# A change to a kernel

A Trainium2 kernel in raw Bass. Each change is traced through the code before it is run; then its result is given, and at the end why.

## The inputs

From the reference program:

~~~python
kernel_name = 'mk_flamingo_gated_d1_seqx_r4_d0d2cd'
~~~

The reference program's inputs, by name, type and shape:

~~~text
x: float32 [4, 512, 512]
ctx_512: float32 [4, 512, 128]
g_xattn: float32 [1]
g_ffn: float32 [1]
L0_xattn_W: float32 [1, 256]
L0_xattn_b: float32 [1]
L0_ffn_gate_w: float32 [16, 512]
L0_ffn_gate_up_packed: int32 [16, 64, 768]
L0_ffn_gate_up_scales: float32 [16, 4, 768]
L0_ffn_down_packed: int32 [16, 48, 512]
L0_ffn_down_scales: float32 [16, 3, 512]
L0_ffn_shared_gate_up_packed: int32 [64, 768]
L0_ffn_shared_gate_up_scales: float32 [4, 768]
L0_ffn_shared_down_packed: int32 [48, 512]
L0_ffn_shared_down_scales: float32 [3, 512]
~~~

## The kernel

This version passes the check below. Parts that the changes do not touch are left out, as marked.

~~~python
import math
from contextlib import ExitStack
import concourse.bass as bass
from concourse import mybir
F32, F16 = mybir.dt.float32, mybir.dt.float16
I32, U16 = mybir.dt.int32, mybir.dt.uint16
ALU = mybir.AluOpType
ACT = mybir.ActivationFunctionType
AX = mybir.AxisListType.X
P = 128
LN_EPS = 1e-5
P_ASEM = 0.6
TOP_K = 4
NIB = 8
NIB_HALF = NIB // 2
X_SCALE = 2.0 ** 4
W_SCALE = 2.0 ** 8
R_SCALE = 2.0 ** 6
CODE_SCALE = 2.0 ** 14
SPLITTER = 2.0 ** 15 + 1
def gated_xattn_moe(nc, x, ctx_512, g_xattn, g_ffn, xattn_w, xattn_b, gate_w, gu_packed, gu_scales,
                    dn_packed, dn_scales, sh_gu_packed, sh_gu_scales, sh_dn_packed, sh_dn_scales, out):
    B, S, H = x.shape
    D = ctx_512.shape[2]
    E = gu_packed.shape[0]
    GU = gu_packed.shape[2]
    I = GU // 2
    NT = B * S // P
    TB = S // P
    HC = H // P
    IC = I // P
    GR = H // NIB
    G_GU = gu_scales.shape[1]
    RG = P // NIB
    NE = E + 1
    T = B * S
    ROW = H + E
    KMAX = T // P
    SLOTS = T * TOP_K // P + E
    DUMP = T
# ... lines 41 to 44 left out
    gu_s_dram = nc.dram_tensor("gu_scale_halves", (2, NE, G_GU, GU), F16, kind="Internal").ap()
    rows_dram = nc.dram_tensor("token_rows", (T + P, ROW), F32, kind="Internal").ap()
    dn_s_dram = nc.dram_tensor("dn_scale_halves", (2, NE, IC, H), F16, kind="Internal").ap()
    with ExitStack() as ctx:
        def sb(name, shape, dt):
            return ctx.enter_context(nc.sbuf_tensor(name, shape, dt))
        def psum(name, shape, dt):
            return ctx.enter_context(nc.psum_tensor(name, shape, dt))
        def sem(name):
            return ctx.enter_context(nc.semaphore(name))
        X = sb("X", [P, NT, H], F32)
        xT = sb("xT", [P, NT, 2, HC, P], F16)
        wgu = sb("wgu", [P, 2, 2, HC, GU], F16)
        wdn = sb("wdn", [P, 2, 2, IC, H], F16)
        gu_raw = sb("gu_raw", [P, 2, GU], I32)
        dn_raw = sb("dn_raw", [P, 2, IC, H], I32)
        gu_sc = sb("gu_sc", [P, 2, 2, GU], F16)
        dn_sc = sb("dn_sc", [P, 2, 2, IC, H], F16)
        gu_half = sb("gu_half", [P, GU], U16)
        dq_sign = sb("dq_sign", [P, GU], U16)
        dq_mag = sb("dq_mag", [P, GU], U16)
        dq_code = sb("dq_code", [P, GU], F16)
        dn_bits = sb("dn_bits", [P, H], I32)
        dn_code = sb("dn_code", [P, H], F16)
        dn_shift = sb("dn_shift", [P, 1], I32)
# ... lines 70 to 113 left out
        tick = sb("tick", [P, 1], F32)
        pool_tick = sb("pool_tick", [P, 1], F32)
        cw = sb("cw", [P, NT, E], F32)
        shared_w = sb("shared_w", [P, 1], F32)
# ... lines 118 to 133 left out
        at = [2 * ROW]
        def in_room_b(shape, dt):
            n = math.prod(shape[1:])
            piece = room_b[:, at[0]:at[0] + n]
            at[0] += n
            assert at[0] <= B * S
            if dt != F32:
                piece = piece.bitcast(dt)
            return piece.rearrange("p (a b) -> p a b", a=shape[1]) if len(shape) == 3 else piece
# ... lines 143 to 160 left out
        tiles_f = sb("tiles_f", [P, E], F32)
# ... lines 162 to 165 left out
        parts_i = sb("parts_i", [P, E], I32)
        later_i = sb("later_i", [P, E], I32)
# ... lines 168 to 173 left out
        wslot = sb("wslot", [P, 2, E], F32)
# ... lines 175 to 192 left out
        ld_w = [sem("ld_w0"), sem("ld_w1")]
# ... lines 194 to 212 left out
        gwT_ready = sem("gwT_ready")
        lg_ps_ready = sem("lg_ps_ready")
        lgh_ready = sem("lgh_ready")
        lsub_ready = sem("lsub_ready")
        exp_ready = sem("exp_ready")
        half_ready = sem("half_ready")
        dq_ready = sem("dq_ready")
        gu_done = sem("gu_done")
        sg_done = sem("sg_done")
        act_done = sem("act_done")
        ah_done = sem("ah_done")
        al_done = sem("al_done")
        at_done = sem("at_done")
        aT_done = sem("aT_done")
        y_done = sem("y_done")
        acc_done = sem("acc_done")
        vs = sem("vector_step")
        dqs = sem("dequant_step")
        st_out = sem("st_out")
        st_rows = [sem("st_rows0"), sem("st_rows1")]
# ... lines 233 to 242 left out
        xTs_done = sem("xTs_done")
        wslot_done = sem("wslot_done")
        yev_done = sem("yev_done")
        added = sem("added")
# ... lines 247 to 249 left out
        def tile_order_h(ap):
            return ap.rearrange("p (c f r) -> p r f c", f=2, r=GR)
        def natural_h(ap):
            return ap.rearrange("p (r f c) -> p r f c", f=2, c=HC)
        def tile_order_i(ap):
            return ap.rearrange("p (t j r) -> p t r j", j=NIB, r=RG)
        def natural_i(ap):
            return ap.rearrange("p (t r j) -> p t r j", j=NIB, r=RG)
        def load_expert(sp, gp, dp, buf, n):
            for f in range(2):
                rows = slice(f * GR, (f + 1) * GR)
                sp.dma_start(gu_raw[rows, buf, :], gp).then_inc(ld_w[buf], 16)
                for hl in range(2):
                    for g in range(G_GU):
                        r0 = f * GR + g * RG
                        sp.dma_start(gu_sc[r0:r0 + RG, buf, hl, :],
                                     gu_s_dram[hl, n, g].unsqueeze(0).broadcast_to([RG, GU])).then_inc(ld_w[buf], 16)
            for j in range(NIB):
                sp.dma_start(dn_raw[j * RG:(j + 1) * RG, buf, :, :],
                             dp.rearrange("(t r) n -> r t n", r=RG)).then_inc(ld_w[buf], 16)
            for hl in range(2):
                sp.dma_start(dn_sc[:, buf, hl, :, :],
                             dn_s_dram[hl, n].unsqueeze(0).broadcast_to([P, IC, H])).then_inc(ld_w[buf], 16)
        LOADS = 2 * (1 + 2 * G_GU) + NIB + 2
        def loaded(n):
            return 16 * LOADS * (n // 2 + 1)
        POOL_CONST = 16
        SPLIT_STEPS = 10
        @block.sync
        def _(sp):
# ... lines 280 to 294 left out
            for hl in range(2):
                sp.dma_start(gu_s_dram[hl].rearrange("e g n -> (e g) n"), sc_h[:, hl, :]).then_inc(st_sc, 16)
                sp.dma_start(dn_s_dram[hl].rearrange("e g n -> (e g) n"), sd_h[:, hl, :]).then_inc(st_sc, 16)
            sp.wait_ge(st_sc, 64)
            load_expert(sp, sh_gu_packed, sh_dn_packed, 0, 0)
# ... lines 300 to 312 left out
            sp.dma_start(rows_dram[0:T, H:ROW].rearrange("(i p) e -> p i e", p=P), cw[:, :, :])\
                .then_inc(st_cw, 16)
            sp.wait_ge(dq_ready, 1)
            load_expert(sp, gu_packed[1], dn_packed[1], 0, 2)
            for b in range(B):
                sp.wait_ge(acc_done, (b + 1) * TB)
                sp.dma_start(out_t[b], X[:, b * TB:(b + 1) * TB, :]).then_inc(st_out, 16)
            sp.wait_ge(dq_ready, 2)
            load_expert(sp, gu_packed[2], dn_packed[2], 1, 3)
            with sp.Fori(1, E // 2 - 1) as h:
                sp.wait_ge(dq_ready, 2 * h + 1)
                load_expert(sp, gu_packed[2 * h + 1], dn_packed[2 * h + 1], 0, 2 * h + 2)
                sp.wait_ge(dq_ready, 2 * h + 2)
                load_expert(sp, gu_packed[2 * h + 2], dn_packed[2 * h + 2], 1, 2 * h + 3)
            sp.wait_ge(dq_ready, E - 1)
            load_expert(sp, gu_packed[E - 1], dn_packed[E - 1], 0, E)
            sp.wait_ge(st_out, 16 * (B + 1))
        @block.gpsimd
        def _(pool):
# ... lines 332 to 334 left out
            nc.gpsimd.memset(mhalf[:, :], -0.5).then_inc(pool_const, 1)
            nc.gpsimd.iota(dn_shift[:, :], [[0, 1]], base=P - 1, channel_multiplier=-1).then_inc(pool_const, 1)
            nc.gpsimd.memset(zeros[:, :], 0.0).then_inc(pool_const, 1)
            nc.gpsimd.memset(tri[:, :], 1.0).then_inc(pool_const, 1)
# ... lines 339 to 350 left out
            for n in range(2 * B):
                pool.wait_ge(ve_ready, n + 1)
                k = 0 if n < B else 1
                cols = slice((n % B) * TB, (n % B + 1) * TB)
                nc.gpsimd.tensor_tensor(rstd[:, k, cols], veps[:, k, cols], mhalf[:, cols], ALU.pow).then_inc(rstd_ready, 1)
            pool.wait_ge(rows_zero, 16)
            for b in range(2):
# ... lines 358 to 361 left out
            def hold_wait():
                nc.gpsimd.tensor_tensor(pool_tick[:, :], ones[:, 0:1], ones[:, 0:1], ALU.mult)
            def gather(s, b):
                col = pool.value_load(slot_i[0:1, 1, bass.ds(s, 1)], min_val=0, max_val=E * KMAX)
                if not isinstance(s, int) or s >= 2:
                    pool.wait_ge(tx_done, s - 1)
                    pool.wait_ge(wslot_done, s - 1)
                pool.wait_ge(route_ready, 1)
                nc.gpsimd.tensor_copy(idx_g[:, b:b + 1], tok[:, bass.ds(col, 1)]).then_inc(idx_g_ready, 1)
                pool.wait_ge(idx_g_ready, s + 1)
                hold_wait()
                nc.gpsimd.indirect_dma_start(xg[:, b, :], None, rows_dram[:, :],
                                             bass.IndirectOffsetOnAxis(idx_g[:, b:b + 1], 0)).then_inc(xg_ld[b], 16)
            def add(s, b):
                col = pool.value_load(slot_i[0:1, 1, bass.ds(s, 1)], min_val=0, max_val=E * KMAX)
                pool.wait_ge(yev_done, s + 1)
                if not isinstance(s, int) or s >= 1:
                    pool.wait_ge(added, 16 * s)
                pool.wait_ge(st_out, 16 * (B + 1))
                nc.gpsimd.tensor_copy(idx_s[:, b:b + 1], tok[:, bass.ds(col, 1)]).then_inc(idx_s_ready, 1)
                pool.wait_ge(idx_s_ready, s + 1)
                hold_wait()
                nc.gpsimd.indirect_dma_start(out[:, :], bass.IndirectOffsetOnAxis(idx_s[:, b:b + 1], 0), y_sb[:, b, :],
                                             None, compute_op=ALU.add).then_inc(added, 16)
            for s in range(4):
                gather(s, s % 2)
# ... lines 388 to 395 left out
        def _(a):
# ... lines 397 to 401 left out
            for hl in range(2):
                a.wait_ge(gwT_ps_ready, hl + 1)
                nc.scalar.activation(gwT[:, :, hl * E:(hl + 1) * E],
                                     tp_ps[hl][:, 0:HC * E // 2].bitcast(F16).rearrange("p (c e) -> p c e", e=E),
# ... lines 406 to 413 left out
            def split_x(i):
                a.wait_ge(xn_ready, i + 1)
                if i >= 2:
                    a.wait_ge(xT_ps_ready, i - 1)
                    a.wait_ge(st_rows[i % 2], 16 * (i // 2))
                nc.scalar.activation(tile_order_h(xhl[:, i % 2, 0, :]), natural_h(xn[:, i % 2, :]),
                                     ACT.Copy).then_inc(xh_ready, 1)
            def copy_xT(i):
                a.wait_ge(xT_ps_ready, i + 1)
                nc.scalar.activation(xT[:, i].rearrange("p a c t -> p (a c t)"), tp_ps[i % 2][:, :].bitcast(F16),
                                     ACT.Copy).then_inc(xT_ready, 1)
# ... lines 425 to 429 left out
            def route():
                a.wait_ge(lg_ps_ready, NT)
                nc.scalar.activation(lgh[:, :, :], lg_ps[:, :].rearrange("p (t k e) -> p t k e", k=2, e=E)[:, :, 1, :],
                                     ACT.Copy).then_inc(lgh_ready, 1)
                a.wait_ge(lsub_ready, 1)
                nc.scalar.activation(r_exp[:, :, :], lg[:, :, :], ACT.Exp).then_inc(exp_ready, 1)
            def activate(s, b):
                a.wait_ge(gu_done, s + 1)
                if not isinstance(s, int) or s >= 2:
                    a.wait_ge(act_done, s - 1)
                nc.scalar.activation(sg[:, b, :], g_ps[b][:, 0:I], ACT.Silu,
                                     scale=1.0 / (X_SCALE * W_SCALE)).then_inc(sg_done, 1)
                a.wait_ge(act_done, s + 1)
                if not isinstance(s, int) or s >= 2:
                    a.wait_ge(at_done, s - 1)
                nc.scalar.activation(tile_order_i(acth[:, b, 0, :]), natural_i(act[:, b, :]), ACT.Copy).then_inc(ah_done, 1)
            def copy_aT(s, b):
                a.wait_ge(at_done, s + 1)
                if not isinstance(s, int) or s >= 2:
                    a.wait_ge(y_done, s - 1)
                nc.scalar.activation(aT[:, b].rearrange("p a c t -> p (a c t)"), at_ps, ACT.Copy).then_inc(aT_done, 1)
            def take_rows(r, b):
                a.wait_ge(xg_ld[b], 8 * (r - b) + 16)
                if not isinstance(r, int) or r >= 2:
                    a.wait_ge(act_done, NT + r - 1)
                nc.scalar.activation(wslot[:, b, :], xg[:, b, H:ROW], ACT.Copy).then_inc(wslot_done, 1)
                a.wait_ge(tx_done, r + 1)
                if not isinstance(r, int) or r >= 2:
                    a.wait_ge(gu_done, NT + r - 1)
                nc.scalar.activation(xTs[:, b, :], xT_ps, ACT.Copy).then_inc(xTs_done, 1)
            def take_y(r, b):
                a.wait_ge(y_done, NT + r + 1)
                if not isinstance(r, int) or r >= 2:
                    a.wait_ge(added, 16 * (r - 1))
                nc.scalar.activation(y_sb[:, b, :], y_ps[b][:, :], ACT.Copy, scale=1.0 / W_SCALE).then_inc(yev_done, 1)
# ... lines 465 to 473 left out
            inner = a.value_load(pairs_i[0:1, 0:1], min_val=E // 2 - 2, max_val=SLOTS // 2 - 2)
            def slot(r, b, rows=True):
                copy_aT(r + (NT - 1), 1 - b)
                if rows:
                    take_rows(r + 1, 1 - b)
                activate(NT + r, b)
                if not isinstance(r, int) or r >= 1:
                    take_y(r - 1, 1 - b)
# ... lines 482 to 491 left out
        def _(v):
            count = [0]
            def step(ins, wait=True):
                count[0] += 1
                ins.then_inc(vs, 1)
                if wait:
                    v.wait_ge(vs, count[0])
            v.wait_ge(ld_sc, 64)
# ... lines 500 to 516 left out
            v.wait_ge(tg_ready, 1)
            step(nc.vector.tensor_scalar(tg[:, 2:3], tg[:, 0:1], P_ASEM, None, ALU.mult), wait=False)
            step(nc.vector.tensor_scalar(tg[:, 3:4], tg[:, 0:1], 1.0 - P_ASEM, None, ALU.mult))
            def norm_stats(st, agg, k, b):
                for i in range(b * TB, (b + 1) * TB):
                    step(nc.vector.bn_stats(st[:, i, :], X[:, i, :]))
                    step(nc.vector.bn_aggr(agg[:, i, :], st[:, i, :]))
                nc.vector.tensor_scalar(veps[:, k, b * TB:(b + 1) * TB], agg[:, b * TB:(b + 1) * TB, 1], LN_EPS, None,
                                        ALU.add).then_inc(ve_ready, 1)
            for b in range(B):
                v.wait_ge(ld_x[b], 16)
                norm_stats(stats, mv, 0, b)
            v.wait_ge(si_ps_ready, 1)
            nc.vector.tensor_scalar(si[:, :], si_ps[:, 0:NT], bias[:, 0:1], None, ALU.add).then_inc(si_ready, 1)
            v.wait_ge(rstd_ready, B)
            step(nc.vector.tensor_scalar(lnA[:, :], rstd[:, 0, :], tg[:, 3:4], None, ALU.mult))
            step(nc.vector.tensor_tensor(lnB[:, :], lnA[:, :], mv[:, :, 0], ALU.mult))
            step(nc.vector.tensor_scalar(lnB[:, :], lnB[:, :], -1.0, None, ALU.mult), wait=False)
            step(nc.vector.tensor_scalar(lnA[:, :], lnA[:, :], 1.0, None, ALU.add))
            for b in range(B):
                for i in range(b * TB, (b + 1) * TB):
# ... lines 538 to 540 left out
                    nc.vector.scalar_tensor_tensor(X[:, i, :], sig[:, i % 2, :], tg[:, 2:3], xmix[:, i % 2, :],
                                                   ALU.mult, ALU.add).then_inc(x1_ready, 1)
                    v.wait_ge(x1_ready, i + 1)
                norm_stats(stats2, mv2, 1, b)
# ... lines 545 to 556 left out
            def route():
# ... lines 558 to 561 left out
                for i in range(NT):
                    step(nc.vector.max(top8[:, i, :], lg[:, i, :]), wait=(i == NT - 1))
                kth = top8[:, :, TOP_K - 1:TOP_K].broadcast_to([P, NT, E])
                step(nc.vector.tensor_tensor(r_gt[:, :, :], lg[:, :, :], kth, ALU.is_gt), wait=False)
                step(nc.vector.tensor_tensor(r_eq[:, :, :], lg[:, :, :], kth, ALU.is_equal))
                nc.vector.tensor_tensor(lg[:, :, :], lg[:, :, :], top8[:, :, 0:1].broadcast_to([P, NT, E]),
                                        ALU.subtract).then_inc(lsub_ready, 1)
                step(nc.vector.tensor_reduce(r_need[:, :], r_gt[:, :, :], AX, ALU.add), wait=False)
                step(nc.vector.memset(r_keep[:, :, :], 1.0))
                step(nc.vector.memset(r_keep[:, :, 0:1], 0.0))
# ... lines 572 to 587 left out
            def ranks():
# ... lines 589 to 594 left out
                step(nc.vector.tensor_tensor(ranki.rearrange("p (e i) -> p e i", i=NT), rank,
                                             rt_ps[:, 0:NT * E].rearrange("p (i e) -> p e i", e=E), ALU.add))
                step(nc.vector.tensor_scalar(rankm, ranki, 7, None, ALU.logical_shift_right))
                step(nc.vector.tensor_copy(rank_k[:, :], rankm))
                step(nc.vector.tensor_scalar(ranki, ranki, P - 1, None, ALU.bitwise_and))
                step(nc.vector.scalar_tensor_tensor(rank_q[:, :, :], ranki.rearrange("p (e i) -> p e i", i=NT), 1.0,
                                                    r_gt[:, :, :].rearrange("p i e -> p e i"), ALU.add, ALU.mult))
                cells = values.rearrange("p (g k) -> p g k", k=KMAX)
                step(nc.vector.tensor_tensor(cells, rank_k[:, :].unsqueeze(2).broadcast_to([P, E * NT, KMAX]),
# ... lines 604 to 607 left out
            def tables():
                step(nc.vector.tensor_scalar(tiles_i[:, :], r_run[:, :, NT - 1], float(P - 1), None, ALU.add))
                step(nc.vector.tensor_scalar(tiles_i[:, :], tiles_i[:, :], 7, None, ALU.logical_shift_right))
                step(nc.vector.tensor_scalar(tiles_f[:, :], tiles_i[:, :], 1.0, None, ALU.max))
                step(nc.vector.tensor_tensor_scan(cum_f[:, :], ones[:, 0:E], tiles_f[:, :], 0.0, ALU.mult, ALU.add))
                step(nc.vector.tensor_copy(odd_i[:, :], cum_f[:, E - 1:E]))
                step(nc.vector.tensor_scalar(odd_i[:, :], odd_i[:, :], 1, None, ALU.bitwise_and))
                step(nc.vector.tensor_copy(odd_f[:, :], odd_i[:, :]))
                for t in (tiles_f, cum_f):
                    step(nc.vector.tensor_tensor(t[:, E - 1:E], t[:, E - 1:E], odd_f[:, :], ALU.add))
                step(nc.vector.tensor_copy(tiles_i[:, :], tiles_f[:, :]), wait=False)
                step(nc.vector.tensor_tensor(first_i[:, :], cum_f[:, :], tiles_f[:, :], ALU.subtract), wait=False)
                step(nc.vector.tensor_scalar(pairs_i[:, :], cum_f[:, E - 1:E], 0.5, -2.0, ALU.mult, ALU.add), wait=False)
                step(nc.vector.tensor_scalar(parts_i[:, :], tiles_f[:, :], float(PARTS), -1.0, ALU.min, ALU.mult))
                step(nc.vector.tensor_scalar(later_i[:, :], parts_i[:, :], -1.0, -1.0, ALU.mult, ALU.add), wait=False)
                step(nc.vector.tensor_scalar(parts_i[:, :], parts_i[:, :], float(PARTS + 1), None, ALU.add))
                by_expert = [P, SLOTS, E]
                step(nc.vector.tensor_tensor(slot_ge, iota_s[:, :].unsqueeze(2).broadcast_to(by_expert),
                                             cum_f[:, :].unsqueeze(1).broadcast_to(by_expert), ALU.is_ge))
                step(nc.vector.tensor_tensor(slot_nt, slot_ge, tiles_f[:, :].unsqueeze(1).broadcast_to(by_expert), ALU.mult))
                for k, t in enumerate((slot_ge, slot_nt)):
                    step(nc.vector.tensor_reduce(slot_f[:, k, :], t, AX, ALU.add))
                step(nc.vector.tensor_copy(slot_i[:, 0, :], slot_f[:, 0, :]), wait=False)
                step(nc.vector.scalar_tensor_tensor(slot_f[:, 1, :], slot_f[:, 0, :], float(KMAX), slot_f[:, 1, :],
                                                    ALU.mult, ALU.subtract))
                step(nc.vector.tensor_tensor(slot_i[:, 1, :], slot_f[:, 1, :], iota_s[:, :], ALU.add))
            def mark_places(e):
                if e >= 2:
                    v.wait_ge(list_ready, e - 1)
                nc.vector.tensor_tensor(onehot[:, e % 2], rank_q[:, e, :].unsqueeze(2).broadcast_to([P, NT, P]),
                                        iota_q[:, :].unsqueeze(1).broadcast_to([P, NT, P]),
                                        ALU.is_equal).then_inc(onehot_ready, 1)
            def lists():
                v.wait_ge(list_ready, E)
                ps = rt_ps[:, 0:E * KMAX]
                step(nc.vector.tensor_scalar(tok0, ps, 0.0, None, ALU.is_equal))
                step(nc.vector.scalar_tensor_tensor(tokf, tok0, dump_row[:, 0:1], ps, ALU.mult, ALU.add))
                step(nc.vector.tensor_scalar(tok[:, 0:E * KMAX], tokf, -1.0, None, ALU.add))
                step(nc.vector.tensor_scalar(tok[:, E * KMAX:], dump_row[:, :], -1.0, None, ALU.add))
                nc.vector.memset(tick[:, 0:1], 0.0).then_inc(route_ready, 1)
            PARTS = HC
            COLS = IC * H // PARTS
            STEPS = 12
            N_STEPS = 2 + PARTS * STEPS
            def dequant(n, buf, k):
                done = n * N_STEPS + 2 + k * STEPS
                c = HC - 1 - k
                at = [0]
                def link(ins, wait=True):
                    at[0] += 1
                    ins.then_inc(dqs, 1)
                    if wait:
                        v.wait_ge(dqs, done + at[0])
                cols = slice(k * COLS, (k + 1) * COLS) if isinstance(k, int) else bass.ds(k * COLS, COLS)
                raw = dn_raw[:, buf].rearrange("p t n -> p (t n)")[:, cols]
                v.wait_ge(dqs, done)
                link(nc.vector.tensor_scalar(dq_sign[:, :], gu_half[:, :], 0x8000, None, ALU.bitwise_and), wait=False)
                link(nc.vector.tensor_scalar(dq_mag[:, :], gu_half[:, :], 3, 0x0E00, ALU.logical_shift_right,
                                             ALU.bitwise_and), wait=False)
                link(nc.vector.tensor_scalar(dn_bits[:, 0:COLS], raw, dn_shift[:, 0:1], None,
                                             ALU.logical_shift_left))
                link(nc.vector.tensor_tensor(dq_mag[:, :], dq_mag[:, :], dq_sign[:, :], ALU.bitwise_or), wait=False)
                link(nc.vector.tensor_scalar(dn_bits[:, 0:COLS], dn_bits[:, 0:COLS], 3, 0x8E000000 - (1 << 32),
                                             ALU.arith_shift_right, ALU.bitwise_and))
                link(nc.vector.tensor_scalar(dq_code[:, :], dq_mag[:, :].bitcast(F16), CODE_SCALE, None, ALU.mult),
                     wait=False)
                link(nc.vector.tensor_scalar(dn_code[:, 0:COLS],
                                             dn_bits[:, 0:COLS].bitcast(F16).rearrange("p (n f) -> p n f", f=2)[:, :, 1],
                                             CODE_SCALE, None, ALU.mult))
                link(nc.vector.tensor_scalar(gu_half[:, :], gu_half[:, :], 4, None, ALU.logical_shift_left), wait=False)
                for hl in range(2):
                    link(nc.vector.tensor_tensor(wgu[:, buf, hl, c, :], dq_code[:, :], gu_sc[:, buf, hl, :], ALU.mult),
                         wait=False)
                for hl in range(2):
                    link(nc.vector.tensor_tensor(wdn[:, buf, hl].rearrange("p t n -> p (t n)")[:, cols],
                                                 dn_code[:, 0:COLS],
                                                 dn_sc[:, buf, hl].rearrange("p t n -> p (t n)")[:, cols], ALU.mult),
                         wait=False)
                assert at[0] == STEPS
            def start_dequant(n, buf):
                if not isinstance(n, int) or n:
                    v.wait_ge(dqs, n * N_STEPS)
                v.wait_ge(ld_w[buf], loaded(n))
                words = gu_raw[:, buf, :].bitcast(U16).rearrange("p (n f) -> p n f", f=2)
                for f in range(2):
                    rows = slice(f * GR, (f + 1) * GR)
                    nc.vector.tensor_copy(gu_half[rows, :], words[rows, :, f]).then_inc(dqs, 1)
            def end_dequant(n):
                v.wait_ge(dqs, (n + 1) * N_STEPS)
                nc.vector.memset(tick[:, 0:1], 0.0).then_inc(dq_ready, 1)
            start_dequant(0, 0)
            for k in range(PARTS):
                dequant(0, 0, k)
            end_dequant(0)
            def slot(s, b, weight, y_tile=None):
                if not isinstance(s, int) or s >= 2:
                    v.wait_ge(at_done, s - 1)
                v.wait_ge(sg_done, s + 1)
                if y_tile is None:
                    v.wait_ge(wslot_done, s + 1 - NT)
                nc.vector.scalar_tensor_tensor(act[:, b, :], gu_ps[:, 2 + b, 0:I], weight, sg[:, b, :], ALU.mult,
                                               ALU.mult).then_inc(act_done, 1)
                v.wait_ge(ah_done, s + 1)
                nc.vector.tensor_tensor(tile_order_i(acth[:, b, 1, :]), natural_i(act[:, b, :]),
                                        tile_order_i(acth[:, b, 0, :]), ALU.subtract).then_inc(al_done, 1)
            def add_y(i):
                v.wait_ge(y_done, i + 1)
                nc.vector.scalar_tensor_tensor(X[:, i, :], y_ps[i % 2][:, :], 1.0 / W_SCALE, X[:, i, :], ALU.mult,
                                               ALU.add).then_inc(acc_done, 1)
            def part_1(k):
                if k == 0:
                    v.wait_ge(list_ready, E)
                    start_dequant(1, 1)
                dequant(1, 1, k)
            work = {0: [route], 2: [ranks, tables], NT - 4: [lists]}
            for e in range(E):
                work.setdefault(3 + e // 2, []).append(lambda e=e: mark_places(e))
            for k in range(PARTS):
                work.setdefault(NT - PARTS + k, []).append(lambda k=k: part_1(k))
            for i in range(NT):
                slot(i, i % 2, shared_w[:, 0:1], y_tile=i)
                if i:
                    add_y(i - 1)
                for w in work.get(i, []):
                    w()
            end_dequant(1)
            def routed_slot(r, e):
                b = r % 2
                slot(r + NT, b, wslot[:, b, bass.ds(e, 1)])
            def expert(e, buf_next, add_last=False):
                at_e = bass.ds(e, 1)
                first = v.value_load(first_i[0:1, at_e], min_val=0, max_val=SLOTS)
                tiles = v.value_load(tiles_i[0:1, at_e], min_val=1, max_val=KMAX + 1)
                n = e + 2
                routed_slot(first, e)
                if add_last:
                    add_y(NT - 1)
                if buf_next is None:
                    with v.If(tiles > 1):
                        with v.Fori(1, tiles) as k:
                            routed_slot(first + k, e)
                    return
                parts = v.value_load(parts_i[0:1, at_e], min_val=1, max_val=PARTS)
                v.wait_ge(y_done, first + NT)
                start_dequant(n, buf_next)
                with v.Fori(0, parts) as k:
                    dequant(n, buf_next, k)
                later = v.value_load(later_i[0:1, at_e], min_val=0, max_val=PARTS - 1)
                with v.If(later > 0):
                    with v.Fori(0, later) as k:
                        routed_slot(first + k + 1, e)
                        dequant(n, buf_next, nc.s_assert_within(parts + k, 1, PARTS - 1,
                                                                   skip_runtime_bounds_check_because='later = PARTS - parts'))
                end_dequant(n)
                with v.If(tiles > PARTS):
                    with v.Fori(PARTS, tiles) as k:
                        routed_slot(first + k, e)
            v.wait_ge(route_ready, 1)
            expert(0, 0, add_last=True)
            expert(1, 1)
            with v.Fori(1, E // 2 - 1) as h:
                expert(2 * h, 0)
                expert(2 * h + 1, 1)
            expert(E - 2, 0)
            expert(E - 1, None)
        @block.tensor
        def _(pe):
# ... lines 775 to 799 left out
            def transpose_x(i):
                pe.wait_ge(xl_ready, i + 1)
                if i >= 2:
                    pe.wait_ge(xT_ready, i - 1)
                dst = tp_ps[i % 2][:, :].bitcast(F16)
                for k in range(2 * HC):
                    mm = nc.tensor.transpose(dst[:, k * P:(k + 1) * P], xhl[:, i % 2].rearrange("p a h -> p (a h)")[:, k * P:(k + 1) * P],
                                             id16[:, :])
                mm.then_inc(xT_ps_ready, 1)
            def route(i):
                pe.wait_ge(xT_ready, i + 1)
                for k in range(2 * HC):
                    mm = nc.tensor.matmul(lg_ps[:, i * 2 * E:(i + 1) * 2 * E], xT[:, i, k // HC, k % HC, :], gwT[:, k % HC, :],
                                          start=(k == 0), stop=(k == 2 * HC - 1))
                mm.then_inc(lg_ps_ready, 1)
# ... lines 815 to 819 left out
            def gate_up(s, b, x, w, half):
                if half == 0 and (not isinstance(s, int) or s >= 2):
                    pe.wait_ge(act_done, s - 1)
                for c in range(half * HC // 2, (half + 1) * HC // 2):
                    for xp, wp in ((0, 0), (0, 1), (1, 0)):
                        for ps, col in ((g_ps, 0), (u_ps, I)):
                            mm = nc.tensor.matmul(ps[b][:, 0:I], x(xp * HC + c), wgu[:, w, wp, c, col:col + I],
                                                  start=(c == 0 and xp == 0 and wp == 0),
                                                  stop=(c == HC - 1 and xp == 1), skip_group_check=True)
                if half == 1:
                    mm.then_inc(gu_done, 1)
            def transpose_act(s, b):
                pe.wait_ge(ah_done, s + 1)
                pe.wait_ge(al_done, s + 1)
                if not isinstance(s, int) or s >= 1:
                    pe.wait_ge(aT_done, s)
                for hl in range(2):
                    for t in range(IC):
                        k = hl * IC + t
                        mm = nc.tensor.transpose(at_ps[:, k * P:(k + 1) * P], acth[:, b, hl, t * P:(t + 1) * P], id16[:, :])
                mm.then_inc(at_done, 1)
            def down(s, b, w, routed):
                pe.wait_ge(aT_done, s + 1)
                if isinstance(s, int) and 2 <= s < NT + 2:
                    pe.wait_ge(acc_done, s - 1)
                elif not isinstance(s, int) or s >= 2:
                    pe.wait_ge(yev_done, s - 1 - NT)
                n = 0
                for t in range(IC):
                    for ap, wp in ((0, 0), (0, 1), (1, 0)):
                        mm = nc.tensor.matmul(y_ps[b][:, :], aT[:, b, ap, t, :], wdn[:, w, wp, t, :],
                                              start=(n == 0), stop=(n == 3 * IC - 1))
                        n += 1
                mm.then_inc(y_done, 1)
            def transpose_rows(r, b):
                pe.wait_ge(xg_ld[b], 8 * (r - b) + 16)
                if not isinstance(r, int) or r >= 1:
                    pe.wait_ge(xTs_done, r)
                halves = xg[:, b, 0:H].bitcast(F16)
                for k in range(2 * HC):
                    mm = nc.tensor.transpose(xT_ps[:, k * P:(k + 1) * P], halves[:, k * P:(k + 1) * P], id16[:, :])
                mm.then_inc(tx_done, 1)
            def count():
                pe.wait_ge(sel_ready, 1)
                nc.tensor.matmul(rt_ps[:, 0:NT * E], tri[:, :], sel16[:, :], start=True, stop=True)
                nc.tensor.matmul(rt_ps[:, NT * E:2 * NT * E], ones16[:, :], sel16[:, :], start=True,
                                 stop=True).then_inc(count_ready, 1)
            def list_tokens(e):
                pe.wait_ge(onehot_ready, e + 1)
                cells = values.rearrange("p (e i k) -> p e i k", i=NT, k=KMAX)
                for i in range(NT):
                    mm = nc.tensor.matmul(rt_ps[:, e * KMAX:(e + 1) * KMAX], onehot[:, e % 2, i, :], cells[:, e, i, :],
                                          start=(i == 0), stop=(i == NT - 1))
                mm.then_inc(list_ready, 1)
            pe.wait_ge(dq_ready, 1)
            for i in range(NT):
                def x(k, i=i):
                    return xT[:, i, k // HC, k % HC, :]
                b = i % 2
                gate_up(i, b, x, 0, 0)
                if i:
# ... lines 881 to 884 left out
                    list_tokens(2 * (i - 4))
                    list_tokens(2 * (i - 4) + 1)
                if i == NT - 1:
                    pe.wait_ge(route_ready, 1)
                    transpose_rows(0, 0)
                gate_up(i, b, x, 0, 1)
                if i:
                    down(i - 1, 1 - b, 0, False)
            inner = pe.value_load(pairs_i[0:1, 0:1], min_val=E // 2 - 2, max_val=SLOTS // 2 - 2)
            def slot(r, b, rows=True):
                s = NT + r
                e = pe.value_load(slot_i[0:1, 0, bass.ds(r, 1)], min_val=0, max_val=E - 1)
                w = (e + 1) % 2
                def x(k):
                    return xTs[:, b, k * P:(k + 1) * P]
                pe.wait_ge(dq_ready, e + 2)
                pe.wait_ge(xTs_done, r + 1)
                gate_up(s, b, x, w, 0)
                transpose_act(s - 1, 1 - b)
                if rows:
                    transpose_rows(r + 1, 1 - b)
                gate_up(s, b, x, w, 1)
                if isinstance(r, int) and r == 0:
                    w_prev = 0
                else:
                    e_prev = pe.value_load(slot_i[0:1, 0, bass.ds(r - 1, 1)], min_val=0, max_val=E - 1)
                    w_prev = (e_prev + 1) % 2
                down(s - 1, 1 - b, w_prev, True)
            slot(0, 0)
            slot(1, 1)
            with pe.Fori(1, inner + 1) as j:
                slot(2 * j, 0)
                slot(2 * j + 1, 1)
            slot(2 * inner + 2, 0)
            slot(2 * inner + 3, 1, rows=False)
            transpose_act(2 * inner + 3 + NT, 1)
            e_last = pe.value_load(slot_i[0:1, 0, bass.ds(2 * inner + 3, 1)], min_val=0, max_val=E - 1)
            down(2 * inner + 3 + NT, 1, (e_last + 1) % 2, True)
_NAMES = ["x", "ctx_512", "g_xattn", "g_ffn", "L0_xattn_W", "L0_xattn_b", "L0_ffn_gate_w", "L0_ffn_gate_up_packed",
          "L0_ffn_gate_up_scales", "L0_ffn_down_packed", "L0_ffn_down_scales", "L0_ffn_shared_gate_up_packed",
          "L0_ffn_shared_gate_up_scales", "L0_ffn_shared_down_packed", "L0_ffn_shared_down_scales"]
def kernel(**inputs):
    import numpy as np
    import concourse.bacc as bacc
    from concourse.bass_utils import run_bass_kernel_spmd
    nc = bacc.Bacc("TRN2", target_bir_lowering=False, num_devices=1)
    arrays, args = {}, []
    for name in _NAMES:
        a = np.ascontiguousarray(inputs[name])
        arrays[f"in_{name}"] = a
        args.append(nc.dram_tensor(f"in_{name}", a.shape, mybir.dt.from_np(a.dtype), kind="ExternalInput").ap())
    b, n, h = inputs["x"].shape
    out = nc.dram_tensor("out", (b * n + P, h), F32, kind="ExternalOutput").ap()
# ... lines 938 to 941 left out
~~~

## The check

Each version is built for the chip and then run in the instruction-level simulator with its race detector on. The run must end, and the outputs must be finite and agree with the reference within bounds. A version can fail by a data race, a semaphore race, a deadlock, NaN or inf, wrong values, a read of memory that it has not written, or a refusal by the build. The simulator fills memory that was never written with NaN and refuses most reads of bytes that still belong to an earlier tile. The race detector takes semaphore waits and drains, with what follows from them, as order. Queue order serves between TensorE's matmuls and transposes, except in the row-tile case below; on another engine it does not order a compute instruction's write after an earlier compute instruction's read, whatever the distance. It also counts as data races, when nothing orders them, two engines on one PSUM bank and 32-partition quadrant, reads included; two matmuls from different row tiles of one tiling mode into one bank and quadrant; and two Pool instructions in which different Q7 cores both read or both write the same 16 partitions, the cores being counted from each operand's start partition. A wait on an engine's compute instruction covers its earlier compute instructions. Most reads of SBUF or PSUM bytes last written under another tensor's name are refused, padding included.

## Change 1, to the kernel above

~~~diff
--- before.py
+++ after.py
@@ -216,6 +216,7 @@
         lsub_ready = sem("lsub_ready")
         exp_ready = sem("exp_ready")
         half_ready = sem("half_ready")
+        dqg_ready = sem("dqg_ready")
         dq_ready = sem("dq_ready")
         gu_done = sem("gu_done")
         sg_done = sem("sg_done")
@@ -258,7 +259,8 @@
         def load_expert(sp, gp, dp, buf, n):
             for f in range(2):
                 rows = slice(f * GR, (f + 1) * GR)
-                sp.dma_start(gu_raw[rows, buf, :], gp).then_inc(ld_w[buf], 16)
+                sp.dma_start(gu_raw[rows, buf, :].bitcast(U16)[:, 0:2 * GU - f], gp.bitcast(U16)[:, f:])\
+                    .then_inc(ld_w[buf], 16)
                 for hl in range(2):
                     for g in range(G_GU):
                         r0 = f * GR + g * RG
@@ -618,9 +620,9 @@
                 step(nc.vector.tensor_copy(tiles_i[:, :], tiles_f[:, :]), wait=False)
                 step(nc.vector.tensor_tensor(first_i[:, :], cum_f[:, :], tiles_f[:, :], ALU.subtract), wait=False)
                 step(nc.vector.tensor_scalar(pairs_i[:, :], cum_f[:, E - 1:E], 0.5, -2.0, ALU.mult, ALU.add), wait=False)
-                step(nc.vector.tensor_scalar(parts_i[:, :], tiles_f[:, :], float(PARTS), -1.0, ALU.min, ALU.mult))
+                step(nc.vector.tensor_scalar(parts_i[:, :], tiles_f[:, :], float(PARTS - 1), -1.0, ALU.min, ALU.mult))
                 step(nc.vector.tensor_scalar(later_i[:, :], parts_i[:, :], -1.0, -1.0, ALU.mult, ALU.add), wait=False)
-                step(nc.vector.tensor_scalar(parts_i[:, :], parts_i[:, :], float(PARTS + 1), None, ALU.add))
+                step(nc.vector.tensor_scalar(parts_i[:, :], parts_i[:, :], float(PARTS), None, ALU.add))
                 by_expert = [P, SLOTS, E]
                 step(nc.vector.tensor_tensor(slot_ge, iota_s[:, :].unsqueeze(2).broadcast_to(by_expert),
                                              cum_f[:, :].unsqueeze(1).broadcast_to(by_expert), ALU.is_ge))
@@ -647,66 +649,87 @@
                 nc.vector.memset(tick[:, 0:1], 0.0).then_inc(route_ready, 1)
             PARTS = HC
             COLS = IC * H // PARTS
-            STEPS = 12
-            N_STEPS = 2 + PARTS * STEPS
-            def dequant(n, buf, k):
-                done = n * N_STEPS + 2 + k * STEPS
-                c = HC - 1 - k
+            G_STEPS, D_STEPS = 7, 5
+            N_STEPS = 1 + PARTS * (G_STEPS + D_STEPS)
+            def dequant(n, buf, g, d, fill=None, free=None):
+                if d is None:
+                    done = n * N_STEPS + 1
+                elif g is None:
+                    done = (n + 1) * N_STEPS - D_STEPS
+                else:
+                    done = n * N_STEPS + 1 + G_STEPS + d * (G_STEPS + D_STEPS)
                 at = [0]
                 def link(ins, wait=True):
                     at[0] += 1
                     ins.then_inc(dqs, 1)
                     if wait:
                         v.wait_ge(dqs, done + at[0])
-                cols = slice(k * COLS, (k + 1) * COLS) if isinstance(k, int) else bass.ds(k * COLS, COLS)
-                raw = dn_raw[:, buf].rearrange("p t n -> p (t n)")[:, cols]
                 v.wait_ge(dqs, done)
-                link(nc.vector.tensor_scalar(dq_sign[:, :], gu_half[:, :], 0x8000, None, ALU.bitwise_and), wait=False)
-                link(nc.vector.tensor_scalar(dq_mag[:, :], gu_half[:, :], 3, 0x0E00, ALU.logical_shift_right,
-                                             ALU.bitwise_and), wait=False)
-                link(nc.vector.tensor_scalar(dn_bits[:, 0:COLS], raw, dn_shift[:, 0:1], None,
-                                             ALU.logical_shift_left))
-                link(nc.vector.tensor_tensor(dq_mag[:, :], dq_mag[:, :], dq_sign[:, :], ALU.bitwise_or), wait=False)
-                link(nc.vector.tensor_scalar(dn_bits[:, 0:COLS], dn_bits[:, 0:COLS], 3, 0x8E000000 - (1 << 32),
-                                             ALU.arith_shift_right, ALU.bitwise_and))
-                link(nc.vector.tensor_scalar(dq_code[:, :], dq_mag[:, :].bitcast(F16), CODE_SCALE, None, ALU.mult),
-                     wait=False)
-                link(nc.vector.tensor_scalar(dn_code[:, 0:COLS],
-                                             dn_bits[:, 0:COLS].bitcast(F16).rearrange("p (n f) -> p n f", f=2)[:, :, 1],
-                                             CODE_SCALE, None, ALU.mult))
-                link(nc.vector.tensor_scalar(gu_half[:, :], gu_half[:, :], 4, None, ALU.logical_shift_left), wait=False)
-                for hl in range(2):
-                    link(nc.vector.tensor_tensor(wgu[:, buf, hl, c, :], dq_code[:, :], gu_sc[:, buf, hl, :], ALU.mult),
-                         wait=False)
-                for hl in range(2):
-                    link(nc.vector.tensor_tensor(wdn[:, buf, hl].rearrange("p t n -> p (t n)")[:, cols],
-                                                 dn_code[:, 0:COLS],
-                                                 dn_sc[:, buf, hl].rearrange("p t n -> p (t n)")[:, cols], ALU.mult),
-                         wait=False)
-                assert at[0] == STEPS
+                if g is not None:
+                    c = HC - 1 - g
+                    link(nc.vector.tensor_scalar(dq_sign[:, :], gu_half[:, :], 0x8000, None, ALU.bitwise_and), wait=False)
+                    link(nc.vector.tensor_scalar(dq_mag[:, :], gu_half[:, :], 3, 0x0E00, ALU.logical_shift_right,
+                                                 ALU.bitwise_and), wait=d is None)
+                if d is not None:
+                    cols = slice(d * COLS, (d + 1) * COLS) if isinstance(d, int) else bass.ds(d * COLS, COLS)
+                    raw = dn_raw[:, buf].rearrange("p t n -> p (t n)")[:, cols]
+                    link(nc.vector.tensor_scalar(dn_bits[:, 0:COLS], raw, dn_shift[:, 0:1], None,
+                                                 ALU.logical_shift_left))
+                if g is not None:
+                    link(nc.vector.tensor_tensor(dq_mag[:, :], dq_mag[:, :], dq_sign[:, :], ALU.bitwise_or),
+                         wait=d is None)
+                if fill:
+                    fill()
+                if d is not None:
+                    link(nc.vector.tensor_scalar(dn_bits[:, 0:COLS], dn_bits[:, 0:COLS], 3, 0x8E000000 - (1 << 32),
+                                                 ALU.arith_shift_right, ALU.bitwise_and))
+                if g is not None:
+                    link(nc.vector.tensor_scalar(dq_code[:, :], dq_mag[:, :].bitcast(F16), CODE_SCALE, None, ALU.mult),
+                         wait=d is None)
+                if d is not None:
+                    link(nc.vector.tensor_scalar(dn_code[:, 0:COLS],
+                                                 dn_bits[:, 0:COLS].bitcast(F16).rearrange("p (n f) -> p n f", f=2)[:, :, 1],
+                                                 CODE_SCALE, None, ALU.mult))
+                if g is not None:
+                    link(nc.vector.tensor_scalar(gu_half[:, :], gu_half[:, :], 4, None, ALU.logical_shift_left), wait=False)
+                    for hl in range(2):
+                        link(nc.vector.tensor_tensor(wgu[:, buf, hl, c, :], dq_code[:, :], gu_sc[:, buf, hl, :], ALU.mult),
+                             wait=False)
+                if d is not None:
+                    if free is not None:
+                        v.wait_ge(y_done, free)
+                    for hl in range(2):
+                        link(nc.vector.tensor_tensor(wdn[:, buf, hl].rearrange("p t n -> p (t n)")[:, cols],
+                                                     dn_code[:, 0:COLS],
+                                                     dn_sc[:, buf, hl].rearrange("p t n -> p (t n)")[:, cols], ALU.mult),
+                             wait=False)
+                assert at[0] == (g is not None) * G_STEPS + (d is not None) * D_STEPS
             def start_dequant(n, buf):
                 if not isinstance(n, int) or n:
                     v.wait_ge(dqs, n * N_STEPS)
                 v.wait_ge(ld_w[buf], loaded(n))
                 words = gu_raw[:, buf, :].bitcast(U16).rearrange("p (n f) -> p n f", f=2)
-                for f in range(2):
-                    rows = slice(f * GR, (f + 1) * GR)
-                    nc.vector.tensor_copy(gu_half[rows, :], words[rows, :, f]).then_inc(dqs, 1)
+                nc.vector.tensor_copy(gu_half[:, :], words[:, :, 0]).then_inc(dqs, 1)
+                dequant(n, buf, 0, None)
+            def end_gate_up(n):
+                v.wait_ge(dqs, (n + 1) * N_STEPS - D_STEPS)
+                nc.vector.memset(tick[:, 0:1], 0.0).then_inc(dqg_ready, 1)
             def end_dequant(n):
                 v.wait_ge(dqs, (n + 1) * N_STEPS)
                 nc.vector.memset(tick[:, 0:1], 0.0).then_inc(dq_ready, 1)
             start_dequant(0, 0)
-            for k in range(PARTS):
-                dequant(0, 0, k)
+            for k in range(1, PARTS):
+                dequant(0, 0, k, k - 1)
+            end_gate_up(0)
+            dequant(0, 0, None, PARTS - 1)
             end_dequant(0)
-            def slot(s, b, weight, y_tile=None):
+            def activations(s, b, weight):
                 if not isinstance(s, int) or s >= 2:
                     v.wait_ge(at_done, s - 1)
                 v.wait_ge(sg_done, s + 1)
-                if y_tile is None:
-                    v.wait_ge(wslot_done, s + 1 - NT)
                 nc.vector.scalar_tensor_tensor(act[:, b, :], gu_ps[:, 2 + b, 0:I], weight, sg[:, b, :], ALU.mult,
                                                ALU.mult).then_inc(act_done, 1)
+            def low_halves(s, b):
                 v.wait_ge(ah_done, s + 1)
                 nc.vector.tensor_tensor(tile_order_i(acth[:, b, 1, :]), natural_i(act[:, b, :]),
                                         tile_order_i(acth[:, b, 0, :]), ALU.subtract).then_inc(al_done, 1)
@@ -714,54 +737,73 @@
                 v.wait_ge(y_done, i + 1)
                 nc.vector.scalar_tensor_tensor(X[:, i, :], y_ps[i % 2][:, :], 1.0 / W_SCALE, X[:, i, :], ALU.mult,
                                                ALU.add).then_inc(acc_done, 1)
-            def part_1(k):
+            def first_weights(k):
                 if k == 0:
                     v.wait_ge(list_ready, E)
                     start_dequant(1, 1)
-                dequant(1, 1, k)
+                if k < PARTS - 1:
+                    dequant(1, 1, k + 1, k)
+                    return
+                end_gate_up(1)
+                dequant(1, 1, None, k)
+                end_dequant(1)
+                start_dequant(2, 0)
             work = {0: [route], 2: [ranks, tables], NT - 4: [lists]}
             for e in range(E):
                 work.setdefault(3 + e // 2, []).append(lambda e=e: mark_places(e))
             for k in range(PARTS):
-                work.setdefault(NT - PARTS + k, []).append(lambda k=k: part_1(k))
+                work.setdefault(NT - PARTS + k, []).append(lambda k=k: first_weights(k))
             for i in range(NT):
-                slot(i, i % 2, shared_w[:, 0:1], y_tile=i)
+                activations(i, i % 2, shared_w[:, 0:1])
+                low_halves(i, i % 2)
                 if i:
                     add_y(i - 1)
                 for w in work.get(i, []):
                     w()
-            end_dequant(1)
+            def head(r, e):
+                b = r % 2
+                v.wait_ge(wslot_done, r + 1)
+                activations(r + NT, b, wslot[:, b, bass.ds(e, 1)])
             def routed_slot(r, e):
-                b = r % 2
-                slot(r + NT, b, wslot[:, b, bass.ds(e, 1)])
+                head(r, e)
+                low_halves(r + NT, r % 2)
             def expert(e, buf_next, add_last=False):
                 at_e = bass.ds(e, 1)
                 first = v.value_load(first_i[0:1, at_e], min_val=0, max_val=SLOTS)
                 tiles = v.value_load(tiles_i[0:1, at_e], min_val=1, max_val=KMAX + 1)
                 n = e + 2
-                routed_slot(first, e)
-                if add_last:
-                    add_y(NT - 1)
                 if buf_next is None:
+                    routed_slot(first, e)
                     with v.If(tiles > 1):
                         with v.Fori(1, tiles) as k:
                             routed_slot(first + k, e)
                     return
-                parts = v.value_load(parts_i[0:1, at_e], min_val=1, max_val=PARTS)
-                v.wait_ge(y_done, first + NT)
-                start_dequant(n, buf_next)
-                with v.Fori(0, parts) as k:
-                    dequant(n, buf_next, k)
-                later = v.value_load(later_i[0:1, at_e], min_val=0, max_val=PARTS - 1)
+                parts = v.value_load(parts_i[0:1, at_e], min_val=1, max_val=PARTS - 1)
+                later = v.value_load(later_i[0:1, at_e], min_val=0, max_val=PARTS - 2)
+                head(first, e)
+                dequant(n, buf_next, 1, 0, fill=lambda: low_halves(first + NT, first % 2), free=first + NT)
+                if add_last:
+                    add_y(NT - 1)
+                with v.If(parts > 1):
+                    with v.Fori(1, parts) as k:
+                        dequant(n, buf_next, k + 1, k)
                 with v.If(later > 0):
                     with v.Fori(0, later) as k:
-                        routed_slot(first + k + 1, e)
-                        dequant(n, buf_next, nc.s_assert_within(parts + k, 1, PARTS - 1,
-                                                                   skip_runtime_bounds_check_because='later = PARTS - parts'))
+                        s = first + k + 1
+                        part = nc.s_assert_within(parts + k, 1, PARTS - 2,
+                                                  skip_runtime_bounds_check_because="later = PARTS - 1 - parts")
+                        head(s, e)
+                        dequant(n, buf_next, part + 1, part, fill=lambda: low_halves(s + NT, s % 2))
+                end_gate_up(n)
+                with v.If(tiles > PARTS - 1):
+                    routed_slot(first + PARTS - 1, e)
+                dequant(n, buf_next, None, PARTS - 1)
                 end_dequant(n)
                 with v.If(tiles > PARTS):
                     with v.Fori(PARTS, tiles) as k:
                         routed_slot(first + k, e)
+                if not isinstance(e, int) or e < E - 2:
+                    start_dequant(n + 1, 1 - buf_next)
             v.wait_ge(route_ready, 1)
             expert(0, 0, add_last=True)
             expert(1, 1)
@@ -871,7 +913,7 @@
                     mm = nc.tensor.matmul(rt_ps[:, e * KMAX:(e + 1) * KMAX], onehot[:, e % 2, i, :], cells[:, e, i, :],
                                           start=(i == 0), stop=(i == NT - 1))
                 mm.then_inc(list_ready, 1)
-            pe.wait_ge(dq_ready, 1)
+            pe.wait_ge(dqg_ready, 1)
             for i in range(NT):
                 def x(k, i=i):
                     return xT[:, i, k // HC, k % HC, :]
@@ -888,6 +930,8 @@
                     pe.wait_ge(route_ready, 1)
                     transpose_rows(0, 0)
                 gate_up(i, b, x, 0, 1)
+                if i == 1:
+                    pe.wait_ge(dq_ready, 1)
                 if i:
                     down(i - 1, 1 - b, 0, False)
             inner = pe.value_load(pairs_i[0:1, 0:1], min_val=E // 2 - 2, max_val=SLOTS // 2 - 2)
@@ -897,7 +941,7 @@
                 w = (e + 1) % 2
                 def x(k):
                     return xTs[:, b, k * P:(k + 1) * P]
-                pe.wait_ge(dq_ready, e + 2)
+                pe.wait_ge(dqg_ready, e + 2)
                 pe.wait_ge(xTs_done, r + 1)
                 gate_up(s, b, x, w, 0)
                 transpose_act(s - 1, 1 - b)
@@ -909,6 +953,7 @@
                 else:
                     e_prev = pe.value_load(slot_i[0:1, 0, bass.ds(r - 1, 1)], min_val=0, max_val=E - 1)
                     w_prev = (e_prev + 1) % 2
+                    pe.wait_ge(dq_ready, e_prev + 2)
                 down(s - 1, 1 - b, w_prev, True)
             slot(0, 0)
             slot(1, 1)
~~~

### Trace

1. Hunks in order.
   - New semaphore `dqg_ready`.
   - `load_expert`: the `gu_raw` load becomes U16, shifted by `f`, with row length `2 * GU - f`.
   - `tables`: `parts_i` and `later_i` now use `PARTS - 1` and `PARTS`.
   - `dequant` takes separate `g` and `d`, plus `fill` and `free`. The counts are 7 and 5, and `N_STEPS = 1 + 12*PARTS`.
   - `start_dequant`: one copy plus gate-up part 0. `end_gate_up` is new.
   - The old `slot` is split into `activations` and `low_halves`. `first_weights`, `head` and `expert` are rewritten.
   - PE waits on `dqg_ready` before gate_up and on `dq_ready` before `down`.

2. The load. For f=1, U16 j of a row holds source j+1, j = 0..2GU-2. `words[:, :, 0]` reads j = 0,2,..,2GU-2, so element n gets source 2n+1, the high half that `words[rows, :, 1]` gave before. Is the unwritten U16 2GU-1 read? It is odd, and no printed line reads odd halves, so no. The source offset is 2 bytes for a 2-byte dtype, legal under the Trainium skill's SBUF page on operand start alignment. Source and destination both have GR rows of 2GU-f. There are still two DMAs, so `LOADS` holds. `bitcast` on a DRAM slice indexed by `2 * h + 1` is a builder question that the printed lines leave open; nothing printed forbids it.

3. Counting `dqs`. Take PARTS=4 as a sample, so N=49. `start_dequant(n)` waits 49n; the copy makes 49n+1, and `dequant(n, buf, 0, None)` has done = 49n+1 and adds 7, giving 49n+8. With d=0, done = 49n+1+7, equal. d=1: 49n+20. d=2: 49n+32, ending at 49n+44. `end_gate_up` waits 49(n+1)-5 = 49n+44. `dequant(n, buf, None, 3)` has the same done and ends at 49n+49. In general 8+12(PARTS-1) = N-5. All agree.

4. Same-engine hazards inside `dequant`.
   - Both parts: sign, mag, bits, with a wait at 3 that covers all three. Then the OR, the bits shift with a wait at 5, code, and dn_code with a wait at 7. The shift of `gu_half` follows the reads covered by the wait at 3. The wgu and wdn multiplies read codes that have landed.
   - Gate-up alone: `wait=d is None` waits at 2, 3 and 4 before shift and multiplies; the wait at 2 covers the sign too.
   - Down alone: waits at 1, 2 and 3.
   - Each call opens with `v.wait_ge(dqs, done)`, so temporaries are not overwritten under a read. The copy into `gu_half` follows the wait on 49n, which covers the last shift.
   - `tick` is written by `end_gate_up` and again by `end_dequant`. The intervening down links are waited on, and such a wait covers the earlier memset.

5. Does `start_dequant(n + 1, 1 - buf_next)` overwrite live weights? Expert e uses index e+1, buffer (e+1)%2. At its end n+1 = e+3, the same buffer, and `wgu[..., HC-1]` is written. The last slot's `activations` waited `sg_done` s+1. ScalarE gives that after `gu_done` s+1, put on the last matmul of gate_up. Every gate_up of expert e is therefore complete. The early call `start_dequant(2, 0)` at i=NT-1 follows `sg_done` NT, so the shared gate_up is finished too.

6. wdn of that buffer is still read by `down` of the expert's last slot. The first writes come in the next expert's `dequant(n, buf_next, 1, 0, ..., free=first + NT)`, after `v.wait_ge(y_done, free)`. A `y_done` of first+NT means that down(first+NT-1), the last slot of the preceding expert, is done. For expert 0 it is NT, the last shared down. Later parts follow on the same queue behind that wait.

7. Can that `free` wait deadlock? PE runs in slot first: gate_up, transpose_act(s-1), gate_up, down(s-1). down(s-1) needs `aT_done` s and `dq_ready` e_prev+2. The latter comes from `end_dequant(e_prev+1)`, issued in expert e_prev-1 or in `first_weights`. The low halves of s-1 were already issued. ScalarE's copy_aT(s-1) precedes `take_rows` and `activate(s)`. `take_rows(r+1)` needs `act_done` NT+r and `tx_done` r+2, and neither depends on this wait. The earlier `down` also needs room in y_ps: down(NT-1) needs `acc_done` NT-2, already given.

8. `fill`: `low_halves` waits `ah_done` s+1. ScalarE gives it after `act_done` s+1 (in `head`) and `at_done` s-1, so it arrives. `low_halves` adds nothing to `dqs`, so the counts stay whole. The act buffer is reused after `at_done` s-1, and PE's transpose waited for both `ah_done` and `al_done`. The lambdas run at once, so `s` binds correctly.

9. Slots and parts, PARTS=4. parts_i = 4 - min(tiles,3), later_i = min(tiles,3) - 1.
   - tiles=1: parts 3, later 0. d=0, then k=1,2; the last down part is alone.
   - tiles=2: parts 2, later 1. d=0,1, then slot 1 with d=2.
   - tiles=3: parts 1, later 2. Slots 1,2 with d=1,2; `If(tiles > 3)` is skipped.
   - tiles=4: slot 3 runs inside that If. tiles=6: slots 4,5 run in the last loop.

   g = d+1 covers 1..3, and c = HC-1-g stays in 2..0. The ranges 1..PARTS-1 and 0..PARTS-2 match the loads, and part ≤ PARTS-2.

10. The shared phase. `first_weights` k=0..2 does g=k+1, d=k; k=3 closes set 1 and starts set 2. Before that, `v.wait_ge(list_ready, E)` is kept ahead of the first write for set 1. Set 2 needs ld_w[0] at loaded(2), and SP issues that after `dq_ready` 1, ahead of the output stores. Set 3 is started at the end of expert 0. SP loads it after `acc_done` NT and `dq_ready` 2, both given by then.

11. Raw buffer reuse: SP loads set 2h+2 after `dq_ready` 2h+1, that is after `end_dequant(2h)`, so all reads of `gu_raw`, `gu_sc` and `dn_raw` are over. The last start is n+1 = E, from e = E-3 in the loop. Expert E-2 skips it through `e < E - 2`, so no missing load is awaited.

12. PE side. gate_up of expert e waits `dqg_ready` e+2, and `end_gate_up(e+1)` makes exactly that. down(0) is preceded by `dq_ready` 1 at i=1. down(NT-1) uses set 0. Later downs wait e_prev+2. The final `down` after the loops has no new wait: e_last is E-1, needing `dq_ready` E+1. If that expert has two or more slots, the previous down waited for it. The odd pad can leave a single tile there, so what covers it? `end_dequant(E)` lies in expert(E-2), ahead on VectorE's queue of the `activations` for that slot. PE waits `al_done` from that slot in `transpose_act`. VectorE had waited `dqs` at (E+1)*N before the tick memset, so the wdn writes precede the `al_done` increment and are ordered.

13. Weighing: counts, buffer reuse, loop coverage and liveness all close. The riskiest new access is the early wgu write of the next set, closed by `v.wait_ge(sg_done, s + 1)`. For wdn it is closed by `v.wait_ge(y_done, free)`. The remainder is the dynamic DRAM bitcast and the left-out lines. The forecast is a pass.

Verdict before the run: it passes the check (chance of passing: 87 in 100).

### Result

The version passed the check.

## Why change 1 passed

A near version failed with a data race:

~~~text
RaceCondition: Single-core race (core 0)
READ(dq_mag) without proper synchronization with prior op WRITE(dq_mag) which is DVE instruction #172, but this READ is only synchronized with DVE instructions through #171.
Prior Instruction I-1757 : DVE TensorTensor wait:S[dequant_step]>=11 out=[dt.uint16@dq_mag_set:[[768, 128], [1, 768]]] in=[dt.uint16@dq_mag_set:[[768, 128], [1, 768]], dt.uint16@dq_sign_set:[[768, 128], [1, 768]]] op=AluOpType.bitwise_or  update:S[dequant_step]++1
[cut]
~~~

From that version to this one:

~~~diff
--- before.py
+++ after.py
@@ -683,11 +683,12 @@
                 if d is not None:
                     link(nc.vector.tensor_scalar(dn_bits[:, 0:COLS], dn_bits[:, 0:COLS], 3, 0x8E000000 - (1 << 32),
-                                                 ALU.arith_shift_right, ALU.bitwise_and), wait=g is None)
+                                                 ALU.arith_shift_right, ALU.bitwise_and))
                 if g is not None:
-                    link(nc.vector.tensor_scalar(dq_code[:, :], dq_mag[:, :].bitcast(F16), CODE_SCALE, None, ALU.mult))
+                    link(nc.vector.tensor_scalar(dq_code[:, :], dq_mag[:, :].bitcast(F16), CODE_SCALE, None, ALU.mult),
+                         wait=d is None)
                 if d is not None:
                     link(nc.vector.tensor_scalar(dn_code[:, 0:COLS],
                                                  dn_bits[:, 0:COLS].bitcast(F16).rearrange("p (n f) -> p n f", f=2)[:, :, 1],
-                                                 CODE_SCALE, None, ALU.mult), wait=g is None)
+                                                 CODE_SCALE, None, ALU.mult))
                 if g is not None:
                     link(nc.vector.tensor_scalar(gu_half[:, :], gu_half[:, :], 4, None, ALU.logical_shift_left), wait=False)
@@ -696,6 +697,4 @@
                              wait=False)
                 if d is not None:
-                    if g is not None:
-                        v.wait_ge(dqs, done + at[0] - 2)
                     if free is not None:
                         v.wait_ge(y_done, free)
~~~

The tightest place is the combined form of `dequant`, with both `g` and `d` given. There the bitwise-or into `dq_mag` is link 4 and has `wait=d is None`, so nothing waits on it directly. `dq_code` reads `dq_mag` at link 6. In between, link 5, the arithmetic shift of `dn_bits`, now keeps the default wait on `done + 5`, which covers link 4. `dn_code` then waits on `done + 7`, covering link 6 and itself before the multiplies.

The near version gave link 5 `wait=g is None`, which is no wait in the combined form. The last wait ahead of link 6 was then `done + 3`. For n = 0, d = 0, `done` is 1 + 7 = 8, so that wait is 11, the `wait:S[dequant_step]>=11` printed on the bitwise_or. The message names that write and an unsynchronised read of `dq_mag`. The reader's instruction is cut, but `dq_code` is the next printed reader.

The rule is that queue order on VectorE does not make a write visible to a later read. The message shows it, and the Trainium skill's VectorE page says that the DRAIN does not make a same-engine read-after-write safe.

The other reuses close too: wgu by `v.wait_ge(sg_done, s + 1)`, wdn by `v.wait_ge(y_done, free)`.

On a chip. No chip run of this version is shown, and a pass in the simulator leaves that open.

The trace in hindsight. Step 4 decided it: "the bits shift with a wait at 5" is the wait missing from the near version, and its counts recount correctly for all three forms. Steps 5, 6 and 12 close the reuse of wgu and wdn and the last `down`.

Step 12 has one false clause, "The odd pad can leave a single tile there". The pad adds `odd_f` to a count of at least 1, so a padded last expert has at least 2 tiles; a single tile occurs only without the pad. The cover it then gives, `al_done` behind `end_dequant(E)`, holds. Step 1 is loose in naming `later_i`: the diff leaves its line unchanged, and only the `parts_i` it is computed from differs.

The pass settles step 2's open doubt about the `bitcast` of a DRAM slice with a loop index. Step 7's liveness argument also needs the Pool and ScalarE loops that issue the gathers and slots, and these are partly left out; the passing run bears them out.

To carry over. When two VectorE dependency chains are interleaved and waits are made conditional on which chain is present, list for each form the last awaited count before every read, and check that it reaches the write that the read needs.
